# A change to a kernel

A Trainium2 kernel in raw Bass. Each change is traced through the code before it is run; then its result is given, and at the end why.

## The inputs

From the reference program:

~~~python
kernel_name = 'mk_seq_preln_d1_jaxref_r8_187753'
_drawn_inputs = setup_inputs
def setup_inputs(seed: int=0):
    np.random.seed(seed)
    _w = jnp.asarray
    def _L0_attn_setup():
        import jax, jax.numpy as jnp
        import numpy as np
        N, L, D_IN, H, HD, D_OUT = (4, 256, 128, 16, 64, 128)
        DIM = H * HD
        key = jax.random.key(seed)
        ks = jax.random.split(key, 5)
        s_in = 1.0 / np.sqrt(D_IN)
        s_d = 1.0 / np.sqrt(DIM)
        return {'data': jax.random.normal(ks[0], (N, L, D_IN), jnp.float32), 'W_qkv': jax.random.uniform(ks[1], (D_IN, 3 * DIM), jnp.float32, -s_in, s_in), 'b_qkv': jax.random.uniform(ks[2], (3 * DIM,), jnp.float32, -s_in, s_in), 'W_out': jax.random.uniform(ks[3], (DIM, D_OUT), jnp.float32, -s_d, s_d), 'b_out': jax.random.uniform(ks[4], (D_OUT,), jnp.float32, -s_d, s_d)}
    _L0_attn_in = _L0_attn_setup()
    def _L0_ffn_setup():
        import jax, jax.numpy as jnp
        import numpy as np
        E = 8
        H = 128
        M = 256
        K = 2
        SE = 1
        BSZ, SEQ = (2, 128)
        W_SCALE = 0.02
        key = jax.random.key(seed)
        ks = jax.random.split(key, 9)
        return {'x': jax.random.normal(ks[0], (BSZ, SEQ, H), jnp.float32), 'gate_w': jax.random.normal(ks[1], (E, H), jnp.float32) * W_SCALE, 'beta': jnp.zeros((E,), jnp.float32), 'gate_proj_w': jax.random.normal(ks[2], (E, H, M), jnp.float32) * W_SCALE, 'up_proj_w': jax.random.normal(ks[3], (E, H, M), jnp.float32) * W_SCALE, 'down_proj_w': jax.random.normal(ks[4], (E, M, H), jnp.float32) * W_SCALE, 'shared_gate_w': jax.random.normal(ks[5], (SE, H, M), jnp.float32) * W_SCALE, 'shared_up_w': jax.random.normal(ks[6], (SE, H, M), jnp.float32) * W_SCALE, 'shared_down_w': jax.random.normal(ks[7], (SE, M, H), jnp.float32) * W_SCALE}
    _L0_ffn_in = _L0_ffn_setup()
    _d = {'L0_attn_data': _L0_attn_in['data'], 'L0_attn_W_qkv': _L0_attn_in['W_qkv'], 'L0_attn_b_qkv': _L0_attn_in['b_qkv'], 'L0_attn_W_out': _L0_attn_in['W_out'], 'L0_attn_b_out': _L0_attn_in['b_out'], 'L0_ffn_gate_w': _L0_ffn_in['gate_w'], 'L0_ffn_beta': _L0_ffn_in['beta'], 'L0_ffn_gate_proj_w': _L0_ffn_in['gate_proj_w'], 'L0_ffn_up_proj_w': _L0_ffn_in['up_proj_w'], 'L0_ffn_down_proj_w': _L0_ffn_in['down_proj_w'], 'L0_ffn_shared_gate_w': _L0_ffn_in['shared_gate_w'], 'L0_ffn_shared_up_w': _L0_ffn_in['shared_up_w'], 'L0_ffn_shared_down_w': _L0_ffn_in['shared_down_w']}
    _x0 = _d['L0_attn_data']
    _d['L0_attn_data'] = jax.random.normal(jax.random.fold_in(jax.random.key(seed), 1), (8, 512, 128), dtype=_x0.dtype)
    del _x0
    return _d
def setup_inputs(seed=0):
    import zlib
    import numpy as np
    out = dict(_drawn_inputs(seed))
    spreads = {'L0_ffn_beta': (0.0, 0.8)}
    factors = {'L0_attn_W_qkv': 3.154,
     'L0_attn_b_out': 3.063,
     'L0_ffn_gate_w': 8.0,
     'L0_ffn_gate_proj_w': 8.0,
     'L0_ffn_up_proj_w': 8.0,
     'L0_ffn_down_proj_w': 8.0,
     'L0_ffn_shared_gate_w': 6.906,
     'L0_ffn_shared_up_w': 6.82,
     'L0_ffn_shared_down_w': 6.831}
    for name, (base, spread) in spreads.items():
        noise = np.random.default_rng([zlib.crc32(name.encode()), seed]).standard_normal(out[name].shape)
        drawn = base * np.exp(spread * noise) if base else spread * noise
        out[name] = jnp.asarray(drawn.astype(out[name].dtype))
    for name, factor in factors.items():
        out[name] = (out[name] * factor).astype(out[name].dtype)
    return out
~~~

## The kernel

This version passes the check below. Parts that the changes do not touch are left out, as marked.

~~~python
import concourse.bass as bass
from concourse import mybir
from contextlib import ExitStack
def preln_attention_moe_kernel(
    nc, x_in, w_qkv, b_qkv, w_out, b_out, gate_w, beta, gate_proj, up_proj, down_proj,
    shared_gate, shared_up, shared_down, out,
):
    fp32, fp32r, fp16, u32 = mybir.dt.float32, mybir.dt.float32r, mybir.dt.float16, mybir.dt.uint32
    ALU, ACT, AX = mybir.AluOpType, mybir.ActivationFunctionType, mybir.AxisListType
    NB, L, D = x_in.shape
    P = 128
    T = NB * L
    NT = T // P
    HD = 64
    DIM = w_out.shape[0]
    NPAIR = DIM // (2 * HD)
    KT = L // P
    NE, M = gate_w.shape[0], gate_proj.shape[2]
    MT = M // P
    EX = NE + 1
    UNITS = NB * NPAIR
    EPS = 1e-5
    SCALE = float(HD) ** -0.5
    SHIFT = 32.0
# ... lines 25 to 27 left out
    with ctx:
# ... lines 29 to 32 left out
        def bank(name, cols=512):
            return ctx.enter_context(nc.psum_tensor(name, [P, cols], fp32))
        def wait(eng, s, n):
            if not isinstance(n, int) or n > 0:
                eng.wait_ge(s, n)
# ... lines 38 to 44 left out
        QK = 2 * 2 * L
        qk = R1[:, 0:4 * QK].rearrange("p (b h s q) -> p b h s q", b=2, h=2, s=4)
        q1, q2, k1, k2 = (qk[:, :, :, j] for j in range(4))
        o = 4 * QK
        wqk = R1[:, o:o + 4096].rearrange("p (r s d) -> p r s d", r=NPAIR, s=4)
        wv_hi = R1[:, o + 4096:o + 5120]
        wv_lo = R1[:, o + 5120:o + 6144]
# ... lines 52 to 56 left out
        nat = R2[:, 0:2048].rearrange("p (s q) -> p s q", s=4)
        oT = R2[:, 2048:3072].rearrange("p (s q) -> p s q", s=2)
        r_wqk = R2[:, 3072:4096].rearrange("p (b s d) -> p b s d", b=2, s=4)
        h_sp = R2[:, :].rearrange("p (b s m q) -> p b s m q", b=2, s=2, m=MT)
        r_x = sb("r_x", [P, 2, D], fp32r)
        r_wo = sb("r_wo", [P, 2, 2, D], fp32r)
        r_b = sb("r_b", [P, 2, 2], fp32)
        VD = 2 * HD + 1
        r_v = sb("r_v", [P, KT, 2, 2, VD], fp16)
        m_row = sb("m_row", [KT, 2, P], fp32r)
        e32 = x_res[:, 0:16, :].rearrange("p (a t) d -> p a (t d)", a=2)
        o_sb = x_res[:, 16:16 + KT, :]
        prob = sb("prob", [P, 2, 2, KT, L], fp16)
        VW = 2 * KT * 2 * NPAIR
        v_all = sb("v_all", [P, VW * VD], fp16)
        v_hl = v_all[:, :].rearrange("p (t h d) -> p t h d", t=2 * KT, d=VD)
        v32 = v_all[:, :].bitcast(fp32)
        sq = prob[:, :, :, :, :].rearrange("p a b c d -> p (a b c d)").bitcast(fp32)
        mx = sb("mx", [P, 2, KT], fp32)
        rec = sb("rec", [P, KT], fp32)
        ident = sb("ident", [P, P], fp32)
# ... lines 78 to 86 left out
        banks = [bank(f"bank{i}") for i in range(2)]
        s_bank = [bank(f"scores{i}", 1024) for i in range(2)]
        o_bank, x_bank = bank("o_bank"), bank("x_bank")
# ... lines 90 to 94 left out
        s_tr, s_xh, s_xl = sem("x_transposed"), sem("x_hi"), sem("x_lo")
# ... lines 96 to 98 left out
        def layernorm(dve, base, first):
            n = base
            for g in range(4):
                a, b = g * GT, (g + 1) * GT
                if first:
                    dve.wait_ge(s_x[g], 16)
                bc = lambda t: t[:, a:b].unsqueeze(2).to_broadcast([P, GT, D])
                dve.reduce_sum(mu[:, a:b], x_res[:, a:b, :], AX.X).then_inc(s_ln, 1)
                n += 1
                dve.wait_ge(s_ln, n)
                dve.tensor_scalar(mu[:, a:b], mu[:, a:b], 1.0 / D, None, ALU.mult).then_inc(s_ln, 1)
# ... lines 110 to 113 left out
            for g in range(4):
                a, b = g * GT, (g + 1) * GT
                bc = lambda t: t[:, a:b].unsqueeze(2).to_broadcast([P, GT, D])
                dve.wait_ge(s_sq, (0 if first else 4) + g + 1)
                dve.reduce_sum(var[:, a:b], sq[:, a * D:b * D].rearrange("p (t d) -> p t d", d=D), AX.X).then_inc(s_ln, 1)
                n += 1
                dve.wait_ge(s_ln, n)
                dve.tensor_scalar(var[:, a:b], var[:, a:b], 1.0 / D, EPS, ALU.mult, ALU.add).then_inc(s_ln, 1)
                n += 1
                dve.wait_ge(s_std, (0 if first else 4) + g + 1)
# ... lines 124 to 126 left out
                dve.tensor_tensor(xn[:, a:b, :], xn[:, a:b, :], bc(rstd), ALU.mult).then_inc(s_ln, 1)
                n += 1
            return n
        LN_STEPS = 4 * 3 + 4 * 4
        def layernorm_act(act, base, first):
            for g in range(4):
                act.wait_ge(s_ln, base + 3 * (g + 1))
                act.activation(sq[:, g * GT * D:(g + 1) * GT * D],
                               yT[:, g * GT * D:(g + 1) * GT * D], ACT.Square).then_inc(s_sq, 1)
            for g in range(4):
                act.wait_ge(s_ln, base + 12 + 4 * g + 2)
                act.activation(var[:, g * GT:(g + 1) * GT], var[:, g * GT:(g + 1) * GT],
                               ACT.Sqrt).then_inc(s_std, 1)
        def transpose_pe(pe, base, done):
            for b in range(NB):
                pe.wait_ge(s_ln, base + 12 + 4 * (b // 2 + 1))
                if done + b >= 2:
                    pe.wait_ge(s_xl, done + b - 1)
                for t in range(KT):
                    last = pe.transpose(banks[b % 2][:, t * P:(t + 1) * P], xn[:, KT * b + t, :], ident[:, :])
                last.then_inc(s_tr, 1)
        def transpose_hi(act, done):
            for b in range(NB):
                act.wait_ge(s_tr, done + b + 1)
                act.activation(xT_hi[:, b * L:(b + 1) * L], banks[b % 2][:, :], ACT.Copy).then_inc(s_xh, 1)
        def transpose_lo(dve, done):
            for b in range(NB):
                dve.wait_ge(s_xh, done + b + 1)
                dve.tensor_tensor(xT_lo[:, b * L:(b + 1) * L], banks[b % 2][:, :],
                                  xT_hi[:, b * L:(b + 1) * L], ALU.subtract).then_inc(s_xl, 1)
        with nc.Block() as block:
            @block.sync
            def _(sp):
                for g in range(4):
                    sp.dma_start(x_res[:, g * GT:(g + 1) * GT, :], x_tok[:, g * GT:(g + 1) * GT, :]).then_inc(s_x[g], 16)
                sp.dma_start(raw_w, w_qkv).then_inc(s_wraw, 16)
                sp.dma_start(raw_wo, w_out.rearrange("(r p) d -> p r d", p=P)).then_inc(s_wraw, 16)
                with nc.allow_non_contiguous_dma(reason="biases by partition"):
                    for s in range(2):
                        sp.dma_start(bqk[:, :, s], b_qkv[s * DIM:(s + 1) * DIM].rearrange("(r p) -> p r", p=P)).then_inc(s_bias, 16)
                    sp.dma_start(bv[:, :], b_qkv[2 * DIM:].rearrange("(r p) -> p r", p=P)).then_inc(s_bias, 16)
                    sp.dma_start(bo[:, :], b_out.rearrange("(p o) -> p o", o=1)).then_inc(s_bias, 16)
                    sp.dma_start(gwT[:, :], gate_w.rearrange("e h -> h e")).then_inc(s_small, 16)
                    sp.dma_start(beta_b[:, :], beta.rearrange("(o e) -> o e", o=1).to_broadcast([P, NE])).then_inc(s_small, 16)
            @block.gpsimd
            def _(pool):
                pool.memset(ident[:, :], 0.0).then_inc(s_cst, 1)
                pool.wait_ge(s_cst, 1)
                pool.affine_select(out=ident[:, :], in_=ident[:, :], compare_op=ALU.not_equal, fill=1.0,
                                   base=0, pattern=[[-1, P]], channel_multiplier=1).then_inc(s_cst, 1)
                pool.wait_ge(s_wraw, 32)
                wq3 = raw_w.rearrange("p (s r d) -> p s r d", s=3, r=NPAIR)
                parts = [(wqk[:, :, 0, :], wqk[:, :, 1, :], wq3[:, 0]), (wqk[:, :, 2, :], wqk[:, :, 3, :], wq3[:, 1]),
                         (wv_hi.rearrange("p (r d) -> p r d", r=NPAIR), wv_lo.rearrange("p (r d) -> p r d", r=NPAIR), wq3[:, 2]),
                         (wo[:, :, 0, :], wo[:, :, 1, :], raw_wo)]
                for hi, lo, raw in parts:
                    pool.tensor_copy(hi, raw).then_inc(s_wsp, 1)
                for n, (hi, lo, raw) in enumerate(parts):
                    pool.wait_ge(s_wsp, n + 1)
                    pool.tensor_tensor(lo, raw, hi, ALU.subtract).then_inc(s_wsp, 1)
            @block.vector
            def _(dve):
                dve.memset(k2[HD:HD + 1].bitcast(fp32), 1.0).then_inc(s_wb, 1)
                layernorm(dve, 0, True)
                transpose_lo(dve, 0)
                dve.wait_ge(s_wb, 2)
                dve.wait_ge(s_bias, 64)
                dve.tensor_tensor(wb[:, :], x_bank[:, 0:1], bo[:, :], ALU.add).then_inc(s_cst, 1)
            @block.scalar
            def _(act):
                layernorm_act(act, 0, True)
                transpose_hi(act, 0)
            @block.tensor
            def _(pe):
                pe.wait_ge(s_cst, 2)
                transpose_pe(pe, 0, 0)
                pe.wait_ge(s_wraw, 32)
                pe.wait_ge(s_bias, 64)
                for r in range(NPAIR):
# ... lines 206 to 249 stand in the diff
            R = HD + 1
            for t in range(2):
                c = (2 * half + t) * P
                dst = s_bank[half][:, t * L:(t + 1) * L]
                pe.matmul(dst, k1[:, par, h, c:c + P], q1[:, par, h, :], start=True, stop=False)
                last = pe.matmul(dst, k2[0:R, par, h, c:c + P], q2[0:R, par, h, :], start=False, stop=True)
            last.then_inc(s_sm, 1)
        def pe_pv(pe, u, par, h, qs):
            if qs[0] == 0:
                pe.wait_ge(s_pl, 4 * u + 2 * h + 2)
                pe.wait_ge(s_lv, 16 * (u // 2 + 1))
                wait(pe, s_on, 2 * u + h)
            for q in qs:
                dst = o_bank[:, q * (HD + 1):(q + 1) * (HD + 1)]
                for t in range(KT):
                    hi = prob[:, 0, h, t, q * P:(q + 1) * P]
                    lo = prob[:, 1, h, t, q * P:(q + 1) * P]
                    v = r_v[:, t, par, h, :]
                    pe.matmul(dst, hi, v[:, 0:HD + 1], start=(t == 0), stop=False)
                    pe.matmul(dst[:, 0:HD], hi, v[:, HD + 1:], start=False, stop=False)
                    last = pe.matmul(dst, lo, v[:, 0:HD + 1], start=False, stop=(t == KT - 1))
            if qs[-1] == KT - 1:
                last.then_inc(s_pv, 1)
        def pe_ot(pe, u, before, n):
            wait(pe, before, n)
            pe.wait_ge(s_on, 2 * u + 2)
# ... lines 276 to 330 stand in the diff
            if half == 0:
                wait(act, s_pv, 2 * u + h - 1)
            act.activation(e32[:, half, :], s_bank[half][:, :], ACT.Exp, scale=SCALE)
            dst = prob[:, 0, h, 2 * half:2 * half + 2, :].rearrange("p t q -> p (t q)")
            act.activation(dst, s_bank[half][:, :], ACT.Exp, scale=SCALE).then_inc(s_exp, 1)
# ... lines 336 to 343 stand in the diff
            act.activation(oT[:, 0], x_bank[:, :], ACT.Copy).then_inc(s_oh, 1)
        def v_slot(u, c, part, eng=None):
            W = NPAIR * VD
# ... lines 347 to 388 stand in the diff
            o3 = o_bank[:, 0:KT * (HD + 1)].rearrange("p (q d) -> p q d", d=HD + 1)
            dve.reciprocal(rec[:, :].unsqueeze(2), o3[:, :, HD:HD + 1]).then_inc(s_rec, 1)
            dve.wait_ge(s_rec, 2 * u + h + 1)
            wait(dve, s_ot, u)
            dve.tensor_tensor(o_sb[:, :, h * HD:(h + 1) * HD], o3[:, :, 0:HD],
                              rec[:, :].unsqueeze(2).to_broadcast([P, KT, HD]), ALU.mult).then_inc(s_on, 1)
        def dve_ol(dve, u):
            dve.wait_ge(s_oh, u + 1)
            wait(dve, s_y, u)
            dve.tensor_tensor(oT[:, 1], x_bank[:, :], oT[:, 0].bitcast(fp32), ALU.subtract).then_inc(s_ol, 1)
        def dve_ya(dve, u):
            n = (u // NPAIR) * L
            y = yT[:, n:n + L] if isinstance(n, int) else yT[:, bass.ds(dve.snap(n), L)]
            dve.wait_ge(s_y, u + 1)
            dve.tensor_tensor(y, x_bank[:, :], y, ALU.add).then_inc(s_ya, 1)
        def dve_vl(dve, u, c):
            src, dst = v_slot(u, c, 0, dve), v_slot(u, c, 1, dve)
# ... lines 406 to 430 stand in the diff
                    pool.wait_ge(s_exp, 4 * u + 2 * h + half + 1)
                    if half == 0:
                        wait(pool, s_pv, 2 * u + h - 1)
                    view = lambda s: prob[:, s, h, 2 * half:2 * half + 2, :].rearrange("p t q -> p (t q)")
                    pool.tensor_tensor(view(1), e32[:, half, :], view(0), ALU.subtract).then_inc(s_pl, 1)
        def move(eng, dst, src):
            if src.dtype == fp32r:
                dst, src = dst.bitcast(fp32), src.bitcast(fp32)
            return eng.dma_start(dst, src)
        def put(sp, u, par, h):
            if h == 0:
                sp.wait_ge(s_kl, u + 1)
            if not (isinstance(u, int) and u < 2):
# ... lines 444 to 452 stand in the diff
        def two(t, n):
            return t[:, n:n + 2] if isinstance(n, int) else t[:, bass.ds(n, 2)]
        def ld_wqk(sp, u):
            wait(sp, s_kl, u)
            move(sp, r_wqk, two(wqk, u % NPAIR)).then_inc(s_lw, 16)
            move(sp, r_b[:, :, :], two(bqk, u % NPAIR)).then_inc(s_lw, 16)
        def ld_wo(sp, u):
            wait(sp, s_y, u)
            move(sp, r_wo[:, :, :, :], two(wo, u % NPAIR)).then_inc(s_lo, 16)
        def ld_x(sp, u):
            wait(sp, s_v, CH + u)
            t = ((u // NPAIR + 1) % NB) * KT + (u % NPAIR) // 2
            src = xT[:, :, t * P:(t + 1) * P] if isinstance(t, int) else xT[:, :, bass.ds(t * P, P)]
            move(sp, r_x[:, :, :], src).then_inc(s_lx, 16)
        def ld_v(sp, u):
            if isinstance(u, int) and u == 0:
                sp.wait_ge(s_vl0, CH)
            wait(sp, s_pv, 2 * u)
            wait(sp, s_vl, 2 * u)
            n, r = u // NPAIR, u % NPAIR
            src = v_all[:, :].rearrange("p (b t r w) -> p b r t w", b=2, t=KT, r=NPAIR // 2)
            dst = r_v[:, :, :, :, :].rearrange("p t r h d -> p t (r h d)")
            if isinstance(u, int):
                src = src[:, n % 2, r // 2]
            else:
                src = src[:, bass.ds(n % 2, 1), bass.ds(r // 2, 1)].rearrange("p a b t w -> p (a b t) w")
            move(sp, dst, src).then_inc(s_lv, 16)
# ... lines 480 to 486 stand in the diff
                put(sp, u + 2, par, 0)
                if par == 1:
                    ld_wqk(sp, u + 3)
            if nxt:
                put_m(sp, u + 1, 1 - par, 1)
            if nxt2:
# ... lines 493 to 498 stand in the diff
            with eng.Fori(1, UNITS // 2 - 1) as i:
                step(eng, 2 * i, 0)
                step(eng, 2 * i + 1, 1)
            step(eng, UNITS - 2, 0, nxt2=False)
            step(eng, UNITS - 1, 1, nxt=False, nxt2=False)
        with nc.Block() as block:
            @block.sync
            def _(sp):
                sp.wait_ge(s_v1, 1)
                ld_wqk(sp, 0)
                for u in range(2):
                    put(sp, u, u, 0)
                    put(sp, u, u, 1)
                ld_wqk(sp, 2)
                ld_x(sp, 0)
                put_m(sp, 0, 0, 0)
                put_m(sp, 0, 0, 1)
                run_units(sp, sp_unit)
                sp.wait_ge(s_lw, 32 * (UNITS // 2 + 1))
                sp.wait_ge(s_lx, 16 * UNITS // 2)
            @block.gpsimd
            def _(pool):
                pool.memset(yT[:, :], 0.0).then_inc(s_yi, 1)
                pool.memset(v_hl[:, :, :, HD:HD + 1], 1.0).then_inc(s_v1, 1)
                run_units(pool, pool_unit)
            @block.scalar
            def _(act):
                for u in range(2):
                    act_hi(act, u, u, 0, s_q, s_qh)
                    act_hi(act, u, u, 1, s_k, s_kh)
                for c in range(CH):
# ... lines 530 to 537 stand in the diff
            def _(dve):
                for u in range(2):
                    dve_lo(dve, u, u, 0, s_qh, s_ql)
                    dve_lo(dve, u, u, 1, s_kh, s_kl)
                for c in range(CH):
                    dve.wait_ge(s_vh, c + 1)
# ... lines 544 to 551 stand in the diff
                run_units(dve, dve_unit)
                dve_norm(dve, UNITS - 1, 1)
                dve_ol(dve, UNITS - 1)
                dve_ya(dve, UNITS - 1)
# ... lines 556 to 563 stand in the diff
                    t = slice((c // 2) * P, (c // 2 + 1) * P)
# ... lines 565 to 574 stand in the diff
                pe_y(pe, UNITS - 1, 1)
        s_yt, s_xr = sem("y_transposed"), sem("x_residual")
        s_lgT, s_lg8, s_lt, s_lg = sem("logitsT"), sem("logitsT_read"), sem("logits_transposed"), sem("logits_read")
        s_gws, s_rt, s_sg, s_wx, s_wxs, s_sel = (
            sem("gate_split"), sem("route_step"), sem("route_exp"), sem("expert_raw"), sem("expert_split"), sem("select"))
        RAW = 3 * M
        gsp = wo[:, 0:1, :, :].rearrange("p o s d -> p (o s) d")
        sel = wo[:, 1:5, :, :].rearrange("p r s d -> p (r s) d")
        lgT = sq[0:NE, 3072:3072 + L]
        small = sq[:, 1024:3072]
        N8 = NT * NE
        lg, zb, mask, tmp, sig, cw = (small[:, j * N8:(j + 1) * N8].rearrange("p (t e) -> p t e", e=NE) for j in range(6))
        top = small[:, 6 * N8:7 * N8].rearrange("p (t e) -> p t e", e=NE)
        idx = small[:, 7 * N8:8 * N8].bitcast(u32).rearrange("p (t e) -> p t e", e=NE)
        cwk = zb
        c4 = sb("c4", [P, KT, NE], fp32)
        iota8 = sb("iota8", [P, NE], fp32)
        selw = sq[:, 0:NE * P].rearrange("p (e m) -> p e m", e=NE)
        with nc.Block() as block:
            @block.sync
            def _(sp):
                for g in range(4):
                    sp.dma_start(x_res[:, g * GT:(g + 1) * GT, :], x_tok[:, g * GT:(g + 1) * GT, :]).then_inc(s_x[g], 16)
                for e in range(EX):
                    g, u_, d_ = ((gate_proj[e], up_proj[e], down_proj[e]) if e < NE
                                 else (shared_gate[0], shared_up[0], shared_down[0]))
                    r = v32[:, e * RAW:(e + 1) * RAW]
                    sp.dma_start(r[:, 0:M], g).then_inc(s_wx, 16)
                    sp.dma_start(r[:, M:2 * M], u_).then_inc(s_wx, 16)
                    sp.dma_start(r[:, 2 * M:3 * M].rearrange("p (m d) -> p m d", m=MT),
                                 d_.rearrange("(m p) d -> p m d", p=P)).then_inc(s_wx, 16)
            @block.gpsimd
            def _(pool):
                pool.memset(gsp.rearrange("p s d -> p (s d)").bitcast(fp32), 0.0).then_inc(s_gws, 1)
                pool.wait_ge(s_gws, 1)
                pool.wait_ge(s_small, 32)
                pool.tensor_copy(gsp[:, 0, 0:NE], gwT[:, :]).then_inc(s_gws, 1)
                pool.wait_ge(s_gws, 2)
                pool.tensor_tensor(gsp[:, 1, 0:NE], gwT[:, :], gsp[:, 0, 0:NE].bitcast(fp32), ALU.subtract).then_inc(s_gws, 1)
                pool.iota(iota8[:, :], pattern=[[1, NE]], base=0, channel_multiplier=0,
                          allow_small_or_imprecise_dtypes=True).then_inc(s_gws, 1)
                pool.wait_ge(s_wx, 48 * EX)
                for e in range(EX):
                    raw = v32[:, e * RAW:(e + 1) * RAW].rearrange("p (s d) -> p s d", s=3)
                    w = w_ex[e].rearrange("p (s k d) -> p s k d", s=3, k=2)
                    pool.tensor_copy(w[:, :, 0, :], raw).then_inc(s_wxs, 1)
                    pool.wait_ge(s_wxs, 2 * e + 1)
                    pool.tensor_tensor(w[:, :, 1, :], raw, w[:, :, 0, :].bitcast(fp32), ALU.subtract).then_inc(s_wxs, 1)
                pool.memset(cT.bitcast(fp32), 0.0).then_inc(s_sel, 1)
                pool.wait_ge(s_ln, 2 * LN_STEPS)
                pool.memset(selw, 0.0).then_inc(s_sel, 1)
                for n, base in enumerate((0, -32)):
                    pool.wait_ge(s_sel, 2 + n)
                    pool.affine_select(out=selw, in_=selw, compare_op=ALU.not_equal, fill=1.0, base=base,
                                       pattern=[[-1, NE], [0, P]], channel_multiplier=1).then_inc(s_sel, 1)
                pool.wait_ge(s_sel, 4)
                pool.tensor_copy(sel, selw).then_inc(s_sel, 1)
            @block.vector
            def _(dve):
                for b in range(NB):
                    dve.wait_ge(s_yt, b + 1)
                    dve.wait_ge(s_x[b // 2], 32)
                    xs = x_res[:, KT * b:KT * (b + 1), :].rearrange("p t d -> p (t d)")
                    dve.tensor_tensor(xs, banks[b % 2][:, :], xs, ALU.add).then_inc(s_xr, 1)
                dve.wait_ge(s_xr, NB)
                layernorm(dve, LN_STEPS, False)
                transpose_lo(dve, NB)
                for b in range(NB):
                    dve.wait_ge(s_lgT, b + 1)
                    wait(dve, s_lt, b)
                    dve.tensor_copy(lgT, o_bank[0:NE, :]).then_inc(s_lg8, 1)
                    dve.wait_ge(s_lt, b + 1)
                    dve.tensor_copy(lg[:, KT * b:KT * (b + 1), :],
                                    x_bank[:, 0:KT * NE].rearrange("p (t e) -> p t e", e=NE)).then_inc(s_lg, 1)
                n = [0]
                def step(ins):
                    ins.then_inc(s_rt, 1)
                    n[0] += 1
                    dve.wait_ge(s_rt, n[0])
                dve.wait_ge(s_lg, NB)
                dve.wait_ge(s_small, 32)
                step(dve.tensor_tensor(zb, lg, beta_b[:, :].unsqueeze(1).to_broadcast([P, NT, NE]), ALU.add))
# ... lines 657 to 667 left out
                step(dve.tensor_tensor(mask, mask, top, ALU.add))
                dve.wait_ge(s_sg, 1)
                step(dve.tensor_scalar(sig, sig, 1.0, None, ALU.add))
                step(dve.reciprocal(cw, sig))
                step(dve.tensor_tensor(cwk, cw, mask, ALU.mult))
            @block.scalar
            def _(act):
# ... lines 675 to 677 left out
                act.activation(sig, lg, ACT.Exp, scale=-1.0).then_inc(s_sg, 1)
            @block.tensor
            def _(pe):
                for b in range(NB):
                    if b >= 2:
                        pe.wait_ge(s_xr, b - 1)
                    for t in range(KT):
                        c = b * L + t * P
                        last = pe.transpose(banks[b % 2][:, t * P:(t + 1) * P], yT[:, c:c + P], ident[:, :])
# ... lines 687 to 690 left out
                for b in range(NB):
# ... lines 692 to 694 left out
                    pe.matmul(o_bank[:, :], gsp[:, 0], hi, start=True, stop=False)
                    pe.matmul(o_bank[:, :], gsp[:, 0], lo, start=False, stop=False)
                    pe.matmul(o_bank[:, :], gsp[:, 1], lo, start=False, stop=False)
                    pe.matmul(o_bank[:, :], gsp[:, 1], hi, start=False, stop=True).then_inc(s_lgT, 1)
                    pe.wait_ge(s_lg8, b + 1)
                    wait(pe, s_lg, b)
                    for t in range(KT):
                        last = pe.transpose(x_bank[:, t * NE:(t + 1) * NE], lgT[:, t * P:(t + 1) * P], ident[0:NE, 0:NE])
# ... lines 703 to 705 left out
        S = {n: sem("m_" + n) for n in names.split()}
        m = S
# ... lines 708 to 715 left out
        c_bank, y_bank, t_bank = banks[0], banks[1], o_bank
# ... lines 717 to 724 left out
        def up(pe, b, e):
# ... lines 726 to 731 left out
            for k in range(MT):
                c = slice(k * P, (k + 1) * P)
                wait(pe, m["silu"], MT * n + k - 1 if e else MT * n)
                split3(pe, g_bank[k], wg[:, 0, c], wg[:, 1, c], hi, lo).then_inc(m["g_done"], 1)
                wait(pe, m["h_done"], MT * n + k - 1 if e else MT * n)
                split3(pe, u_bank[k], wu[:, 0, c], wu[:, 1, c], hi, lo).then_inc(m["u_done"], 1)
        def down(pe, b, e):
# ... lines 739 to 744 left out
            for k in range(MT):
                first, final = e == 0 and k == 0, e == EX - 1 and k == MT - 1
                pe.matmul(y_bank[:, :], wd[:, 0, k], hs[:, 0, k], start=first, stop=False)
# ... lines 748 to 750 left out
        with nc.Block() as block:
            @block.tensor
            def _(pe):
                def block_of(pe, b):
                    wait(pe, m["c_copied"], b + 1)
                    wait(pe, m["out_done"], b)
                    for t in range(KT):
                        last = pe.transpose(t_bank[0:NE, t * P:(t + 1) * P], c4[:, t, :], ident[:, :])
# ... lines 759 to 766 left out
                    for t in range(KT):
                        last = pe.transpose(t_bank[:, t * P:(t + 1) * P], y_sb[:, t * P:(t + 1) * P], ident[:, :])
# ... lines 769 to 771 left out
            def _(act):
                def high(b, e, k):
# ... lines 774 to 776 left out
                    act.activation(h_sp[:, e % 2, 0, k], hf[:, k], ACT.Copy).then_inc(m["h_hi"], 1)
                def block_of(act, b):
                    wait(act, m["c_transposed"], b + 1)
                    wait(act, m["c_bcast"], NE * b)
                    act.activation(cT[0:NE, :], t_bank[0:NE, :], ACT.Copy).then_inc(m["c_hi"], 1)
                    for e in range(EX):
                        n = EX * b + e
                        if e < NE:
# ... lines 785 to 789 left out
                            act.activation(cb[:, e % 2], c_bank[:, :], ACT.Copy).then_inc(m["c_read"], 1)
# ... lines 791 to 804 left out
                    act.activation(y_sb, y_bank[:, :], ACT.Copy).then_inc(m["y_read"], 1)
                blocks(act, block_of)
            @block.gpsimd
            def _(pool):
                def block_of(pool, b):
                    for e in range(NE):
                        n = EX * b + e
                        wait(pool, m["c_read"], NE * b + e + 1)
                        for k in range(MT):
# ... lines 814 to 818 left out
                            pool.tensor_tensor(sc[:, k], sl[:, k], cb[:, e % 2], ALU.mult).then_inc(m["sc_done"], 1)
                blocks(pool, block_of)
            @block.vector
            def _(dve):
# ... lines 823 to 827 left out
                def block_of(dve, b):
                    wait(dve, m["c_transposed"], b)
                    dve.tensor_copy(c4[:, :, :], cwk[:, bass.ds(KT * b, KT), :]).then_inc(m["c_copied"], 1)
# ... lines 831 to 833 left out
                    for e in range(EX):
                        n = EX * b + e
                        for k in range(MT):
# ... lines 837 to 842 left out
                            src = sc if e < NE else sl
                            dve.tensor_tensor(hf[:, k], u_bank[k], src[:, k], ALU.mult).then_inc(m["h_done"], 1)
# ... lines 845 to 848 left out
                    xs = x_res[:, bass.ds(KT * b, KT), :].rearrange("p t d -> p (t d)")
                    dve.tensor_tensor(o_out[:, 0], t_bank[:, :], xs, ALU.add).then_inc(m["out_done"], 1)
                blocks(dve, block_of)
            @block.sync
            def _(sp):
                def block_of(sp, b):
                    wait(sp, m["out_done"], b + 1)
                    sp.dma_start(out_tok[:, bass.ds(KT * b, KT), :],
# ... lines 857 to 879 left out
~~~

## The check

Each version is built for the chip and then run in the instruction-level simulator with its race detector on. The run must end, and the outputs must be finite and agree with the reference within bounds. A version can fail by a data race, a semaphore race, a deadlock, NaN or inf, wrong values, a read of memory that it has not written, or a refusal by the build. The simulator fills memory that was never written with NaN and refuses most reads of bytes that still belong to an earlier tile.

## Change 1, to the kernel above

~~~diff
--- before.py
+++ after.py
@@ -206,44 +206,41 @@
                     last = pe.matmul(x_bank[:, 0:1], raw_wo[:, r, :], bv[:, r:r + 1], start=(r == 0), stop=(r == NPAIR - 1))
                 last.then_inc(s_wb, 1)
         names = ("q_done k_done v_done ot_done y_done mt_done max_mm s_mm pv_mm exp_done q_hi k_hi v_hi "
-                 "o_hi mrow q_lo k_lo v_lo o_lo maxed o_norm o_rec y_acc p_lo put m_put0 m_put1 ld_wqk ld_wo ld_x ld_v v_lo_first y_init v_ones")
+                 "o_hi mrow q_lo k_lo v_lo o_lo maxed o_norm o_rec y_acc p_lo put0 put1 m_put0 m_put1 ld_wqk ld_wo ld_x ld_v v_lo_first y_init v_ones")
         S = {n: sem(n) for n in names.split()}
         s_q, s_k, s_v, s_ot, s_y, s_mt = (S[n] for n in ("q_done", "k_done", "v_done", "ot_done", "y_done", "mt_done"))
         s_mm, s_sm, s_pv = S["max_mm"], S["s_mm"], S["pv_mm"]
         s_exp, s_qh, s_kh, s_vh, s_oh, s_mr = (S[n] for n in ("exp_done", "q_hi", "k_hi", "v_hi", "o_hi", "mrow"))
         s_ql, s_kl, s_vl, s_ol, s_mx, s_on, s_rec, s_ya = (
             S[n] for n in ("q_lo", "k_lo", "v_lo", "o_lo", "maxed", "o_norm", "o_rec", "y_acc"))
-        s_pl, s_put, s_mp = S["p_lo"], S["put"], (S["m_put0"], S["m_put1"])
+        s_pl, s_put, s_mp = S["p_lo"], (S["put0"], S["put1"]), (S["m_put0"], S["m_put1"])
         s_lw, s_lo, s_lx, s_lv = S["ld_wqk"], S["ld_wo"], S["ld_x"], S["ld_v"]
         s_yi, s_v1, s_vl0 = S["y_init"], S["v_ones"], S["v_lo_first"]
         CH = NPAIR
-        PUT = 6 * 16
+        PUT = 3 * 16
+        qv_bank, k_bank = banks
+        max_bank = ((k_bank, qv_bank, x_bank, k_bank), (x_bank, qv_bank, k_bank, k_bank))
+        mt_rows = (x_bank[0:KT, 0:P], k_bank[0:KT, 0:P])
         def split3(pe, out_ap, sta_hi, sta_lo, mov_hi, mov_lo):
             pe.matmul(out_ap, sta_hi, mov_hi, start=True, stop=False)
             pe.matmul(out_ap, sta_hi, mov_lo, start=False, stop=False)
             return pe.matmul(out_ap, sta_lo, mov_hi, start=False, stop=True)
-        def pe_q(pe, u, par, x_hi, x_lo):
+        def pe_q(pe, u, par, x_hi, x_lo, before, n):
+            wait(pe, before, n)
             pe.wait_ge(s_lw, 32 * (u // 2 + 1))
-            if isinstance(u, int) and u < 2:
-                wait(pe, s_kl, u)
-            else:
-                pe.wait_ge(s_mr, 2 * u - 1)
-            split3(pe, x_bank[:, :], r_wqk[:, par, 0], r_wqk[:, par, 1], x_hi, x_lo).then_inc(s_q, 1)
-        def pe_k(pe, u, par, x_hi, x_lo):
-            pe.wait_ge(s_ql, u + 1)
-            split3(pe, x_bank[:, :], r_wqk[:, par, 2], r_wqk[:, par, 3], x_hi, x_lo).then_inc(s_k, 1)
-        def pe_max(pe, u, par, h, ts):
-            if h == 0 and ts[0] == 0:
-                pe.wait_ge(s_put, PUT * (u + 1))
-            for t in ts:
-                g = 8 * u + 4 * h + t
-                wait(pe, s_mx, g - 1)
-                pe.matmul(banks[t % 2][:, :], q1[:, par, h, t * P:(t + 1) * P], k1[:, par, h, :],
-                          start=True, stop=True).then_inc(s_mm, 1)
-        def pe_mt(pe, u, h, before, n):
+            split3(pe, qv_bank[:, :], r_wqk[:, par, 0], r_wqk[:, par, 1], x_hi, x_lo).then_inc(s_q, 1)
+        def pe_k(pe, u, par, x_hi, x_lo, before, n):
             wait(pe, before, n)
+            split3(pe, k_bank[:, :], r_wqk[:, par, 2], r_wqk[:, par, 3], x_hi, x_lo).then_inc(s_k, 1)
+        def pe_max(pe, u, par, h, t, before, n):
+            if t == 0:
+                pe.wait_ge(s_put[h], PUT * (u + 1))
+            wait(pe, before, n)
+            pe.matmul(max_bank[h][t][:, :], q1[:, par, h, t * P:(t + 1) * P], k1[:, par, h, :],
+                      start=True, stop=True).then_inc(s_mm, 1)
+        def pe_mt(pe, u, h):
             pe.wait_ge(s_mx, 8 * u + 4 * h + 4)
-            pe.transpose(x_bank[0:KT, 0:P], mx[:, h, :], ident[:, :]).then_inc(s_mt, 1)
+            pe.transpose(mt_rows[h], mx[:, h, :], ident[:, :]).then_inc(s_mt, 1)
         def pe_scores(pe, u, par, h, half):
             wait(pe, s_exp, 4 * u + 2 * h + half - 1)
             pe.wait_ge(s_mp[h], 16 * (u + 1))
@@ -276,55 +273,60 @@
             for t in range(KT):
                 last = pe.transpose(x_bank[:, t * P:(t + 1) * P], o_sb[:, t, :], ident[:, :])
             last.then_inc(s_ot, 1)
-        def pe_y(pe, u, par, before=None, n=0):
+        def pe_y(pe, u, par):
             pe.wait_ge(s_ol, u + 1)
-            if before:
-                pe.wait_ge(before, n)
             pe.wait_ge(s_lo, 16 * (u // 2 + 1))
             split3(pe, x_bank[:, :], r_wo[:, par, 0], r_wo[:, par, 1], oT[:, 0], oT[:, 1]).then_inc(s_y, 1)
         def pe_v(pe, u, c, before, n):
             wait(pe, before, n)
             pe.wait_ge(s_lx, 16 * (u // 2 + 1))
             h = slice(c * L, (c + 1) * L)
-            split3(pe, x_bank[:, :], r_x[:, 0], r_x[:, 1], wv_hi[:, h], wv_lo[:, h]).then_inc(s_v, 1)
+            split3(pe, qv_bank[:, :], r_x[:, 0], r_x[:, 1], wv_hi[:, h], wv_lo[:, h]).then_inc(s_v, 1)
         def x_of(u):
             n = u // NPAIR
             if isinstance(n, int):
                 return xT_hi[:, n * L:(n + 1) * L], xT_lo[:, n * L:(n + 1) * L]
             return xT_hi[:, bass.ds(n * L, L)], xT_lo[:, bass.ds(n * L, L)]
         def pe_unit(pe, u, par, first=False, nxt=True, nxt2=True):
+            v, g = u + 1, 8 * (u + 1)
             pe_scores(pe, u, par, 0, 0)
             if nxt:
-                pe_max(pe, u + 1, 1 - par, 0, (0, 1))
+                pe_max(pe, v, 1 - par, 0, 0, s_mr, 2 * v)
+                pe_max(pe, v, 1 - par, 0, 1, *((s_mx, g) if first else (s_vl, 2 * u)))
             if not first:
                 pe_pv(pe, u - 1, 1 - par, 1, (0, 1))
             if nxt:
-                pe_max(pe, u + 1, 1 - par, 0, (2, 3))
+                pe_max(pe, v, 1 - par, 0, 2, *((s_mx, g) if first else (s_ya, u - 1)))
+                pe_max(pe, v, 1 - par, 0, 3, s_mx, g + 1)
             if not first:
                 pe_pv(pe, u - 1, 1 - par, 1, (2, 3))
-            if nxt:
-                pe_mt(pe, u + 1, 0, *((s_mr, 2) if first else (s_vl, 2 * u)))
             pe_scores(pe, u, par, 0, 1)
-            if nxt2:
-                pe_q(pe, u + 2, par, *x_of(u + 2))
-            if nxt:
-                pe_max(pe, u + 1, 1 - par, 1, (0, 1))
+            if nxt:
+                pe_mt(pe, v, 0)
+            if nxt2:
+                pe_q(pe, u + 2, par, *x_of(u + 2), s_mx, g + 2)
+            if nxt:
+                pe_max(pe, v, 1 - par, 1, 0, s_mr, 2 * v + 1)
+            if nxt2:
+                pe_k(pe, u + 2, par, *x_of(u + 2), s_mx, g + 4)
             pe_scores(pe, u, par, 1, 0)
             if nxt:
-                pe_max(pe, u + 1, 1 - par, 1, (2, 3))
-            if nxt2:
-                pe_k(pe, u + 2, par, *x_of(u + 2))
+                pe_max(pe, v, 1 - par, 1, 1, *((s_ql, u + 3) if nxt2 else (s_mx, g + 2)))
             if not first:
-                pe_ot(pe, u - 1, *((s_kl, u + 3) if nxt2 else (s_mr, 2 * u + 3) if nxt else (s_ya, u - 1)))
+                pe_ot(pe, u - 1, *((s_mx, g + 5) if nxt else (s_ya, u - 1)))
+            if nxt:
+                pe_max(pe, v, 1 - par, 1, 2, *((s_kl, u + 3) if nxt2 else (s_mx, g + 4)))
+            if nxt2:
+                pe_v(pe, u, par, s_mx, g + 6)
             pe_scores(pe, u, par, 1, 1)
             if nxt:
-                pe_mt(pe, u + 1, 1, *((s_kl, u + 3) if first else (s_ol, u)))
+                pe_max(pe, v, 1 - par, 1, 3, s_mx, g + 7)
             pe_pv(pe, u, par, 0, (0, 1))
+            if nxt:
+                pe_mt(pe, v, 1)
             if not first:
-                pe_y(pe, u - 1, 1 - par, *((s_mr, 2 * u + 4) if nxt else ()))
+                pe_y(pe, u - 1, 1 - par)
             pe_pv(pe, u, par, 0, (2, 3))
-            if nxt2:
-                pe_v(pe, u, par, *((s_mr, 2 * u + 4) if first else (s_ya, u)))
         def act_exp(act, u, h, half):
             act.wait_ge(s_sm, 4 * u + 2 * h + half + 1)
             wait(act, s_pl, 4 * u + 2 * h + half - 1)
@@ -336,8 +338,9 @@
         def act_hi(act, u, par, s, done, own):
             act.wait_ge(done, u + 1)
             if s == 0:
-                wait(act, s_put, PUT * u)
-            act.activation(nat[:, 2 * s], x_bank[:, :], ACT.Identity, bias=r_b[:, par, s:s + 1]).then_inc(own, 1)
+                for h in range(2):
+                    wait(act, s_put[h], PUT * u)
+            act.activation(nat[:, 2 * s], banks[s][:, :], ACT.Identity, bias=r_b[:, par, s:s + 1]).then_inc(own, 1)
         def act_oh(act, u):
             act.wait_ge(s_ot, u + 1)
             wait(act, s_y, u)
@@ -347,42 +350,36 @@
             at = 2 * W * (((u // NPAIR + 1) % 2) * KT + (u % NPAIR) // 2) + c * W
             rows = v_all[:, at:at + W] if isinstance(u, int) else v_all[:, bass.ds(eng.snap(at), W)]
             return rows.rearrange("p (h d) -> p h d", d=VD)[:, :, slice(0, HD) if part == 0 else slice(HD + 1, VD)]
-        x3 = x_bank[:, :].rearrange("p (h d) -> p h d", d=HD)
+        x3 = qv_bank[:, :].rearrange("p (h d) -> p h d", d=HD)
         def act_vh(act, u, c):
             dst = v_slot(u, c, 0, act)
             act.wait_ge(s_v, CH + u + 1)
             act.activation(dst, x3, ACT.Copy).then_inc(s_vh, 1)
-        def act_mr(act, u, h):
-            act.wait_ge(s_mt, 2 * u + h + 1)
-            wait(act, s_mp[h], 16 * u)
-            act.activation(m_row[:, h, :], x_bank[0:KT, 0:P], ACT.Copy, bias=SHIFT, scale=-1.0).then_inc(s_mr, 1)
         def act_unit(act, u, par, first=False, nxt=True, nxt2=True):
             act_exp(act, u, 0, 0)
-            if not first and nxt:
-                act_vh(act, u - 1, 1 - par)
-            if nxt:
-                act_mr(act, u + 1, 0)
             act_exp(act, u, 0, 1)
             if nxt2:
                 act_hi(act, u + 2, par, 0, s_q, s_qh)
+                act_hi(act, u + 2, par, 1, s_k, s_kh)
             act_exp(act, u, 1, 0)
-            if nxt2:
-                act_hi(act, u + 2, par, 1, s_k, s_kh)
             if not first:
                 act_oh(act, u - 1)
+            if nxt2:
+                act_vh(act, u, par)
             act_exp(act, u, 1, 1)
-            if nxt:
-                act_mr(act, u + 1, 1)
         def dve_lo(dve, u, par, s, hi_done, own):
             dve.wait_ge(hi_done, u + 1)
-            dve.scalar_tensor_tensor(out=nat[:, 2 * s + 1], in0=x_bank[:, :], scalar=r_b[:, par, s:s + 1],
+            dve.scalar_tensor_tensor(out=nat[:, 2 * s + 1], in0=banks[s][:, :], scalar=r_b[:, par, s:s + 1],
                                      in1=nat[:, 2 * s].bitcast(fp32), op0=ALU.add, op1=ALU.subtract).then_inc(own, 1)
-        def dve_max(dve, u, h, ts):
-            if ts[0] == 0:
+        def dve_max(dve, u, h, t):
+            if t == 0:
                 wait(dve, s_mt, 2 * u + h - 1)
-            for t in ts:
-                dve.wait_ge(s_mm, 8 * u + 4 * h + t + 1)
-                dve.reduce_max(mx[:, h, t:t + 1], banks[t % 2][:, :], AX.X).then_inc(s_mx, 1)
+            dve.wait_ge(s_mm, 8 * u + 4 * h + t + 1)
+            dve.reduce_max(mx[:, h, t:t + 1], max_bank[h][t][:, :], AX.X).then_inc(s_mx, 1)
+        def dve_mr(dve, u, h):
+            dve.wait_ge(s_mt, 2 * u + h + 1)
+            wait(dve, s_mp[h], 16 * u)
+            dve.tensor_scalar(m_row[:, h, :], mt_rows[h], -1.0, SHIFT, ALU.mult, ALU.add).then_inc(s_mr, 1)
         def dve_norm(dve, u, h):
             dve.wait_ge(s_pv, 2 * u + h + 1)
             wait(dve, s_on, 2 * u + h)
@@ -406,25 +403,33 @@
             dve.wait_ge(s_vh, CH + u + 1)
             dve.tensor_tensor(dst, x3, src, ALU.subtract).then_inc(s_vl, 2)
         def dve_unit(dve, u, par, first=False, nxt=True, nxt2=True):
-            if nxt:
-                dve_max(dve, u + 1, 0, (0, 1))
-            if not first and nxt:
-                dve_vl(dve, u - 1, 1 - par)
-            if nxt:
-                dve_max(dve, u + 1, 0, (2, 3))
+            v = u + 1
+            if nxt:
+                for t in range(KT):
+                    dve_max(dve, v, 0, t)
             if not first:
                 dve_norm(dve, u - 1, 1)
+            if nxt:
+                dve_mr(dve, v, 0)
+                dve_max(dve, v, 1, 0)
             if nxt2:
                 dve_lo(dve, u + 2, par, 0, s_qh, s_ql)
             if nxt:
-                dve_max(dve, u + 1, 1, (0, 1))
-                dve_max(dve, u + 1, 1, (2, 3))
+                dve_max(dve, v, 1, 1)
             if nxt2:
                 dve_lo(dve, u + 2, par, 1, s_kh, s_kl)
+            if nxt:
+                dve_max(dve, v, 1, 2)
             if not first:
                 dve_ol(dve, u - 1)
+            if nxt2:
+                dve_vl(dve, u, par)
+            if nxt:
+                dve_max(dve, v, 1, 3)
+                dve_mr(dve, v, 1)
+            dve_norm(dve, u, 0)
+            if not first:
                 dve_ya(dve, u - 1)
-            dve_norm(dve, u, 0)
         def pool_unit(pool, u, par, first=False, nxt=True, nxt2=True):
             for h in range(2):
                 for half in range(2):
@@ -444,9 +449,9 @@
                 sp.wait_ge(s_sm, 4 * (u - 2) + 2 * h + 2)
             A, B = slice(0, HD), slice(HD, P)
             src = (A, B)[h]
-            move(sp, qk[A, par, h, 0:3], nat[src, 0:3]).then_inc(s_put, 16)
-            move(sp, qk[B, par, h, 0:4:2], nat[src, 0:4:3]).then_inc(s_put, 16)
-            move(sp, k2[A, par, h], nat[src, 2]).then_inc(s_put, 16)
+            move(sp, qk[A, par, h, 0:3], nat[src, 0:3]).then_inc(s_put[h], 16)
+            move(sp, qk[B, par, h, 0:4:2], nat[src, 0:4:3]).then_inc(s_put[h], 16)
+            move(sp, k2[A, par, h], nat[src, 2]).then_inc(s_put[h], 16)
         def put_m(sp, u, par, h):
             sp.wait_ge(s_mr, 2 * u + h + 1)
             move(sp, q2[HD:HD + 1, par, h, :], m_row[:, h, :]).then_inc(s_mp[h], 16)
@@ -480,7 +485,6 @@
         def sp_unit(sp, u, par, first=False, nxt=True, nxt2=True):
             if par == 0:
                 ld_v(sp, u)
-                ld_wo(sp, u)
             if nxt:
                 put_m(sp, u + 1, 1 - par, 0)
             if nxt2:
@@ -493,6 +497,8 @@
                 put(sp, u + 2, par, 1)
                 if par == 1:
                     ld_x(sp, u + 1)
+            if par == 0:
+                ld_wo(sp, u)
         def run_units(eng, step):
             step(eng, 0, 0, first=True)
             step(eng, 1, 1)
@@ -530,8 +536,6 @@
                     act.wait_ge(s_v, c + 1)
                     act.activation(v_hl[:, c // 2, (c % 2) * NPAIR:(c % 2 + 1) * NPAIR, 0:HD],
                                    s_bank[c % 2][:, 0:L].rearrange("p (h d) -> p h d", d=HD), ACT.Copy).then_inc(s_vh, 1)
-                act_mr(act, 0, 0)
-                act_mr(act, 0, 1)
                 run_units(act, act_unit)
                 act_oh(act, UNITS - 1)
             @block.vector
@@ -544,8 +548,10 @@
                     h = slice((c % 2) * NPAIR, (c % 2 + 1) * NPAIR)
                     dve.tensor_tensor(v_hl[:, c // 2, h, HD + 1:], s_bank[c % 2][:, 0:L].rearrange("p (h d) -> p h d", d=HD),
                                       v_hl[:, c // 2, h, 0:HD], ALU.subtract).then_inc(s_vl0, 1)
-                dve_max(dve, 0, 0, range(KT))
-                dve_max(dve, 0, 1, range(KT))
+                for h in range(2):
+                    for t in range(KT):
+                        dve_max(dve, 0, h, t)
+                    dve_mr(dve, 0, h)
                 dve.wait_ge(s_yi, 1)
                 dve.tensor_scalar(yT[:, :], yT[:, :], wb[:, 0:1], None, ALU.add).then_inc(s_yi, 1)
                 dve.wait_ge(s_yi, 2)
@@ -556,8 +562,8 @@
             @block.tensor
             def _(pe):
                 for u in range(2):
-                    pe_q(pe, u, u, *x_of(u))
-                    pe_k(pe, u, u, *x_of(u))
+                    pe_q(pe, u, u, *x_of(u), s_ql, u)
+                    pe_k(pe, u, u, *x_of(u), s_kl, u)
                 for c in range(CH):
                     if c >= 2:
                         pe.wait_ge(s_vl0, c - 1)
@@ -565,10 +571,12 @@
                     h = slice((c % 2) * L, (c % 2 + 1) * L)
                     split3(pe, s_bank[c % 2][:, 0:L], xT_hi[:, t], xT_lo[:, t], wv_hi[:, h], wv_lo[:, h]).then_inc(s_v, 1)
                 pe.wait_ge(s_vl0, CH)
-                pe_max(pe, 0, 0, 0, range(KT))
-                pe_max(pe, 0, 0, 1, range(KT))
-                pe_mt(pe, 0, 0, s_kl, 2)
-                pe_mt(pe, 0, 1, s_mr, 1)
+                for t, before in enumerate(((s_kl, 2), (s_ql, 2), (s_kl, 0), (s_mx, 1))):
+                    pe_max(pe, 0, 0, 0, t, *before)
+                pe_mt(pe, 0, 0)
+                for t, before in enumerate(((s_mr, 1), (s_mx, 2), (s_mx, 4), (s_mx, 7))):
+                    pe_max(pe, 0, 0, 1, t, *before)
+                pe_mt(pe, 0, 1)
                 run_units(pe, pe_unit)
                 pe_pv(pe, UNITS - 1, 1, 1, range(KT))
                 pe_ot(pe, UNITS - 1, s_ya, UNITS - 1)
~~~

### Trace

1. Hunks in order.
- Names: `put` splits into `put0`, `put1`; `PUT` = 48; `qv_bank, k_bank = banks`; tables `max_bank`, `mt_rows`; `pe_q`/`pe_k` write banks 0/1 behind a `before` wait; `pe_max` takes one t; `pe_mt` loses `before`.
- `pe_y` loses `before`; `pe_v` writes qv_bank; `pe_unit` reordered.
- `act_hi` waits on both put semaphores, reads `banks[s]`.
- `x3` views qv_bank; `act_mr` removed; `act_unit` reordered.
- `dve_lo` reads `banks[s]`; `dve_max` per t; new `dve_mr`; `dve_unit` reordered.
- `put` increments `s_put[h]`; `ld_wo` moves to the end of `sp_unit`.
- Prologues of act, dve, pe rewritten.

2. Counts. Each `put` gives 3 × 16 = 48 on `s_put[h]`, matching `PUT`. `s_mx` gains 8 per unit, `s_mr` and `s_mt` 2; NPAIR = CH = 8, UNITS = 64. The increments match the formulas.

3. Prologue, q and k. The old chain was q0, k0 (after `s_ql` 1), q1 (after `s_kl` 1). Now `pe_q(pe, u, u, *x_of(u), s_ql, u)` makes q1 wait `s_ql` 1 only, and k1 waits `s_kl` 1. PSUM reuse is covered: `dve_lo` waits `hi_done`, so both readers are finished. `nat`: act_hi(1, s=0) waits both puts at 48, which covers every read of `nat` for unit 0; act_hi(1, s=1) follows that wait on the same sequencer. Is the first-block read `x_bank[:, 0:1]` at risk? It lies in the earlier Block, and the first x_bank write now comes later than before.

4. Prologue, maxima. h=0 banks: k (after `s_kl` 2), qv (after `s_ql` 2), x (no wait, first use), k (after `s_mx` 1). mt(0,0) writes x_bank after `s_mx` 4. h=1: x after `s_mr` 1, qv after `s_mx` 2, k after `s_mx` 4, k after `s_mx` 7 (h1 t2 read). mt(0,1) writes k_bank after `s_mx` 8. DVE order max h0, mr(0,0), max h1, mr(0,1) fits with no cycle.

5. k_bank in a unit, g = 8(u+1). max(v,0,0) waits `s_mr` 2v, which is mr(u,1), the reader of `mt_rows[1]`. max(v,0,3) waits g+1. `pe_k` waits g+4. max(v,1,2) waits `s_kl` u+3, the `dve_lo` of unit u+2. max(v,1,3) waits g+7, mt(v,1) waits 8v+8. For u=62 (no nxt2) max(v,1,2) waits g+4, the last reader. Every write is behind its reader.

6. qv_bank. max(v,0,1) waits `s_vl` 2u: vl(j) is now in unit j and adds 2, so 2u means vl(u−1) is done. First unit: `s_mx` 8 covers the prologue read at 6. `pe_q` waits g+2; max(v,1,1) waits `s_ql` u+3; `pe_v` waits g+6. At u=62 max(63,0,1) waits 124 = 62 vl calls (u=0..61), reachable; max(63,1,1) waits g+2. `act_vh` precedes vl through `s_vh`. Closed by those waits.

7. x_bank. max(v,0,2) waits `s_ya` u−1. The last writer is pe_y(u−2), issued in unit u−1 and read by ya(u−2), which brings `s_ya` to u−1. At u=1 the wait is 0: unit 0 has no ot or y, and its last x_bank use is max(1,1,0), read at `s_mx` 13; TensorE waited `s_mx` 15 and 16 in unit 0. mt(v,0) waits 8v+4; max(v,1,0) waits `s_mr` 2v+1; ot(u−1) waits g+5; y(u−1) waits `s_ol` u. At u=63 ot(62) waits `s_ya` 62 = ya(61), and max(63,1,0) was read before TensorE's wait g+7 in unit 62. The final ot waits `s_ya` 63. Covered.

8. `r_b` and `ld_wqk`. `ld_wqk(u+3)` waits `s_kl` u+3, covering q and k of u+2 and their readers. In the prologue ld_wqk(2) waits `s_kl` 2; q1 and lo(1,0) precede lo(1,1) through matmul order and DVE order. Formerly `pe_k` sat behind `s_ql`; now act_hi(k) reads `r_b` after `s_k`, and TensorE passed the `s_lw` wait in `pe_q` earlier. Sound.

9. `nat` in steady state. act_hi(u+2,0) waits both puts at 48(u+2), so put(u+1) has landed. `put` h=0 waits `s_kl` u+1; lo(s=0) precedes lo(s=1) on VectorE, both act halves precede those. One put set per semaphore is in flight at a time, since put(u+2) needs act_hi, which waited for the previous count. The Trainium skill, DMA: Bandwidth & Descriptors, warns that two DMAs in flight on one semaphore can satisfy a partial count; here each wait names the full total issued.

10. `m_row` and `mx`. `dve_mr` waits `s_mt` and `s_mp[h]` 16u, as `act_mr` did. `dve_max` t=0 waits `s_mt` 2u+h−1, covering mt(u−1,h). VectorE reading PSUM with immediates into an fp32r tile: `dve_lo` writes `nat[:, 2*s+1]`, whose dtype (lines 52–56) is left out; `nat[:, 2*s].bitcast(fp32)` suggests fp32r, so a VectorE fp32r output is plausible. One PSUM input only.

11. `put_m` overwrites q2 row HD of slot par. put_m(u+1) against scores(u−1) reading that slot: mr(v,h) follows mt(v,h), which TensorE issues after those scores, and matmuls complete in order. And against `put`, which writes `qk[B, par, h, 0:4:2]` (q1, k1) and q2 only on rows A: disjoint from row 64.

12. Deadlock, SP order in unit u: ld_v, put_m(v,0), put(u+2,0), ld_wqk, put_m(v,1), put(u+2,1), ld_x, ld_wo. ld_wo(u) waits `s_y` u = y(u−1), issued late in TensorE unit u; y(u) in unit u+1 needs it. y(u−1) for even u needs `s_lo` 16(u/2), from ld_wo(u−2). put_m(u+2,0) behind it is needed only by scores(u+2). No cycle. ld_v(u) waits `s_pv` 2u (pv(u−1,1), early in unit u) and `s_vl` 2u; pv(u,0) needs it late in unit u. pv(u−1,1) needs no later SP item. ld_x(u+1) waits `s_v` CH+u+1 = pe_v(u), now earlier.

13. DVE against PE. DVE does max(v,0,0..3), then norm(u−1,1): PE issues max t2, t3 before pv(2,3) with waits already reachable. ot needs `s_on` 2u and g+5; max(v,1,0) needs mr(v,0), after norm. max(v,1,2) follows ot on PE; ol follows it on DVE; act oh(u−1) follows exp(1,0), and scores(1,0) is issued earlier. vh needs pe_v, which needs g+6 only. scores(1,1) waits exp(1,0)-range counts. pv(u,0) waits `s_on` 2u. max(v+1,0,0) needs mr(v,1), before norm(u,0). ya(u−1) follows y. act hi(u+2) waits put(u+1,1), issued in SP unit u−1 after put_m(u,1), which needs mr(u,1) of DVE unit u−1. All acyclic.

14. `v_all`. vh(u) now writes one unit earlier, into half (n+1)%2. At u = 8n it overwrites data of batch n−1, last read by ld_v(8n−2); pv(8n−2) waited `s_lv` on TensorE before pe_v(u), so it is ordered. ld_v(8) waits `s_vl` 16 = vl(0..7). At unit 0, act_vh touches columns 0:HD, apart from the ones column; q0 sits behind `s_lw`, issued after `s_v1`. `o_sb`: norm(u,0) waits `s_ot` u, unchanged.

15. Weighing. No unordered pair, unreachable count or cycle came up. The riskiest access is mt(v,1) and max(v+1,0,0) sharing k_bank with `dve_mr`, closed by `pe_max(pe, v, 1 - par, 0, 0, s_mr, 2 * v)`. Residual risks are one more semaphore and registers in the loop, whose limits cannot be summed from the printed lines. The version is expected to pass.

Verdict before the run: it passes the check (chance of passing: 77 in 100).

### Result

The version passed the check.

## Why change 1 passed

A near version failed with a data race:

~~~text
PsumBankConflict: PSUM bank conflict (core 0): Activation READ(o_bank) and the earlier PE WRITE(o_bank) both use PSUM bank 6, partitions 0-31, and nothing orders them: the earlier instruction is PE instruction #169 and engine Activation is only synchronized with PE instructions through #145.
Prior Instruction I-1503 :  PE Matmult out=[dt.float32@o_bank_set+195:[[512, 128], [1, 65]]] in=[dt.float16@r_v_set+1548:[[2064, 128], [1, 65]], dt.float16@prob_set+6016:[[8192, 128], [1, 128]]] start_tensor_calc=False stop_tensor_calc=True tile_size=(128, 128) tile_position=(0, 0)  update:S[pv_mm]++1
[cut]
~~~

From that version to this one (the hunks that bear on the fault; 5 others are left out):

~~~diff
--- before.py
+++ after.py
@@ -221,5 +221,5 @@
         qv_bank, k_bank = banks
         max_bank = ((k_bank, qv_bank, x_bank, k_bank), (x_bank, qv_bank, k_bank, k_bank))
-        mt_rows = o_bank[0:KT, 3 * P:4 * P]
+        mt_rows = (x_bank[0:KT, 0:P], k_bank[0:KT, 0:P])
         def split3(pe, out_ap, sta_hi, sta_lo, mov_hi, mov_lo):
             pe.matmul(out_ap, sta_hi, mov_hi, start=True, stop=False)
@@ -240,7 +240,6 @@
                       start=True, stop=True).then_inc(s_mm, 1)
         def pe_mt(pe, u, h):
-            wait(pe, s_mr, 2 * u + h)
             pe.wait_ge(s_mx, 8 * u + 4 * h + 4)
-            pe.transpose(mt_rows, mx[:, h, :], ident[:, :]).then_inc(s_mt, 1)
+            pe.transpose(mt_rows[h], mx[:, h, :], ident[:, :]).then_inc(s_mt, 1)
         def pe_scores(pe, u, par, h, half):
             wait(pe, s_exp, 4 * u + 2 * h + half - 1)
@@ -293,5 +292,5 @@
             pe_scores(pe, u, par, 0, 0)
             if nxt:
-                pe_max(pe, v, 1 - par, 0, 0, s_mx, g)
+                pe_max(pe, v, 1 - par, 0, 0, s_mr, 2 * v)
                 pe_max(pe, v, 1 - par, 0, 1, *((s_mx, g) if first else (s_vl, 2 * u)))
             if not first:
@@ -308,5 +307,5 @@
                 pe_q(pe, u + 2, par, *x_of(u + 2), s_mx, g + 2)
             if nxt:
-                pe_max(pe, v, 1 - par, 1, 0, s_mx, g + 3)
+                pe_max(pe, v, 1 - par, 1, 0, s_mr, 2 * v + 1)
             if nxt2:
                 pe_k(pe, u + 2, par, *x_of(u + 2), s_mx, g + 4)
@@ -357,13 +356,7 @@
             act.wait_ge(s_v, CH + u + 1)
             act.activation(dst, x3, ACT.Copy).then_inc(s_vh, 1)
-        def act_mr(act, u, h):
-            act.wait_ge(s_mt, 2 * u + h + 1)
-            wait(act, s_mp[h], 16 * u)
-            act.activation(m_row[:, h, :], mt_rows, ACT.Copy, bias=SHIFT, scale=-1.0).then_inc(s_mr, 1)
         def act_unit(act, u, par, first=False, nxt=True, nxt2=True):
             act_exp(act, u, 0, 0)
             act_exp(act, u, 0, 1)
-            if nxt:
-                act_mr(act, u + 1, 0)
             if nxt2:
                 act_hi(act, u + 2, par, 0, s_q, s_qh)
@@ -375,6 +368,4 @@
                 act_vh(act, u, par)
             act_exp(act, u, 1, 1)
-            if nxt:
-                act_mr(act, u + 1, 1)
         def dve_lo(dve, u, par, s, hi_done, own):
             dve.wait_ge(hi_done, u + 1)
@@ -386,4 +377,8 @@
             dve.wait_ge(s_mm, 8 * u + 4 * h + t + 1)
             dve.reduce_max(mx[:, h, t:t + 1], max_bank[h][t][:, :], AX.X).then_inc(s_mx, 1)
+        def dve_mr(dve, u, h):
+            dve.wait_ge(s_mt, 2 * u + h + 1)
+            wait(dve, s_mp[h], 16 * u)
+            dve.tensor_scalar(m_row[:, h, :], mt_rows[h], -1.0, SHIFT, ALU.mult, ALU.add).then_inc(s_mr, 1)
         def dve_norm(dve, u, h):
             dve.wait_ge(s_pv, 2 * u + h + 1)
~~~

The row-max transpose is the fragile place: TensorE must stay out of its bank until the reader finishes. The Trainium skill, PSUM — Partial Sum Buffer, states that two engines on one bank × quadrant collide even at different addresses. The message agrees.

The near version had `mt_rows = o_bank[0:KT, 3 * P:4 * P]`, columns 384 to 511. `pe_pv` writes columns 0 to 259 of that bank. I-1503 is the closing `pe_pv` matmul: 195 = 3 × 65 gives q = 3, 6016 = 4096 + 1536 + 384 gives h = 0, and 1548 = 3 × 516 gives par 0. The reader is likely `act_mr(act, u + 1, 1)` in unit 0. It waits on `s_mt` and `s_mp[h]`, and #169 − #145 = 24, the matmuls of `pe_pv(pe, u, par, 0, (2, 3))` issued after that transpose.

This version uses `mt_rows = (x_bank[0:KT, 0:P], k_bank[0:KT, 0:P])`. The next write to each bank waits for `dve_mr`: `s_mr, 2 * v + 1` for x_bank and `s_mr, 2 * v` for k_bank. `pe_pv` is unchanged; in the attention block its bank's other user is `dve_norm`, ordered by `s_pv` and `s_on`. The chip: not run.

The trace in hindsight. The forecast was right; steps 5 and 7 decided it through the two `s_mr` waits. Four false statements, none altering the outcome:
- Step 9, "each wait names the full total issued": the prologue `pe_max` waits for 48 on `s_put[0]` while unit 1's `put` may be issued, total 96. It is safe because that `put` follows `act_hi`'s wait for 48.
- Step 12, "needed only by scores(u+2)": `dve_mr` of unit u+3 also waits for that `put_m`, at 16(u+3).
- Step 13, "needs g+6 only": `pe_v` also waits on `s_lx`.
- Step 13, "scores(1,1) waits exp(1,0)-range counts": `pe_scores` with h = 1 and half = 1 waits for `s_exp` 4u+2, which is exp(0,1), the earlier reader of the same `s_bank[1]`; exp(1,0) brings 4u+3.

Step 10 guessed the fp32r output's legality, since the lines that give the dtype of `nat` are left out. The build accepted it, and the added semaphore and loop registers too.

To carry over. When PSUM banks are reassigned in raw Bass, list the users per bank × quadrant rather than per column range. Within a Block, check that the next TensorE write after each result is ordered behind its reader, as by a wait on the last reader's semaphore at or before that write.
